# A change to a kernel

A Trainium2 kernel in Tile. Each change is traced through the code before it is run; then its result is given, and at the end why.

## The inputs

The reference program's inputs, by name, type and shape:

~~~text
L0_attn_x: float32 [2, 2048, 256]
L0_attn_ln_gamma: float32 [256]
L0_attn_ln_beta: float32 [256]
L0_attn_W_in: float32 [1024, 256]
L0_attn_conv_w: float32 [512, 1, 4]
L0_attn_conv_b: float32 [512]
L0_attn_W_out: float32 [256, 512]
L0_attn_A: float32 [16, 16]
L0_attn_Bm: float32 [16, 512]
L0_attn_Cm: float32 [16, 512]
L0_ffn_Wq: float32 [256, 512]
L0_ffn_bq: float32 [512]
L0_ffn_bn_gamma: float32 [64]
L0_ffn_bn_beta: float32 [64]
L0_ffn_sub_key0: float32 [32, 32]
L0_ffn_sub_key1: float32 [32, 32]
L0_ffn_expert_down: float32 [256, 256]
L0_ffn_expert_up: float32 [256, 256]
L1_attn_Wq: float32 [256, 256]
L1_attn_bq: float32 [256]
L1_attn_Wk: float32 [256, 256]
L1_attn_bk: float32 [256]
L1_attn_Wv: float32 [256, 256]
L1_attn_bv: float32 [256]
L1_attn_Wo: float32 [256, 256]
L1_attn_bo: float32 [256]
L1_ffn_gate_w: float32 [8, 256]
L1_ffn_gate_b: float32 [8]
L1_ffn_w1: float32 [8, 256, 1024]
L1_ffn_b1: float32 [8, 1024]
L1_ffn_w2: float32 [8, 1024, 256]
L1_ffn_b2: float32 [8, 256]
~~~

## The kernel

This version passes the check below. Parts that the changes do not touch are left out, as marked.

~~~python
from contextlib import ExitStack
import numpy as np
import concourse.bass as bass
import concourse.tile as tile
from concourse import mybir
from concourse._compat import with_exitstack
F32 = mybir.dt.float32
I32 = mybir.dt.int32
AF = mybir.ActivationFunctionType
ALU = mybir.AluOpType
AX = mybir.AxisListType
PSUM = bass.MemoryType.PSUM
DRAM = bass.MemoryType.DRAM
P = 128
B, L, D = 2, 2048, 256
T = B * L
NT = T // P
SW = 512
NST = T // SW
TPS = SW // P
SPB = L // SW
EPS = 1e-5
DI, DS, DC = 512, 16, 4
NI = DI // P
TAU = 4
NBLK = SW // TAU
PERIOD = 68.0
PLAN = dict(
# ... lines 29 to 41 left out
    largest=((67.04, 66.16, 66.17, 66.10), (79.84, 84.11, 84.91, 83.34), (87.86, 88.97, 88.20, 91.73), (116.10, 119.26, 117.05, 115.66)),
# ... lines 43 to 46 left out
    products=((82.01, 79.31), (94.08, 92.53), (114.32, 113.41), (129.20, 128.99)),
    folded=(86.64, 102.13, 120.23, 145.37), pairs_turned=(87.99, 106.94, 122.90, 148.32),
    pairs_end=(104.52, 111.04, 127.74, 150.11), up=(115.81, 155.35), up_end=(119.07, 155.73), scales=159.19,
# ... lines 50 to 55 stand in the diff
NOROW = 1.0 * 2 ** 20
NPC = 2
PH, PQ, PK = 8, 64, 32
PE_N = 256
SENT = -5.0
GONE = -1e30
AH, HD = 16, 16
# ... lines 63 to 68 stand in the diff
PP_GAMMA, PP_BETA, PP_CW, PP_CB, PP_BQ, PP_BNG, PP_BNB, PP_RB, PP_QROW, PP_B1 = 0, 2, 4, 20, 24, 28, 29, 30, 34, 38
PP_N = PP_B1 + E * NF
M_ID, M_TRI, M_ONE, M_MASK, M_AVG, M_SEL = range(6)
@with_exitstack
def layers_kernel(
    ctx: ExitStack,
# ... lines 75 to 103 left out
):
    nc = tc.nc
    V, S, G, PE = nc.vector, nc.scalar, nc.gpsimd, nc.tensor
    keep = ctx.enter_context(tc.tile_pool(name="keep", bufs=1))
# ... lines 108 to 111 left out
    mats = keep.tile([P, 6, P], F32, name="mats")
# ... lines 113 to 116 left out
    for st in range(NST):
# ... lines 118 to 122 left out
    ident = mats[:, M_ID, :]
    def col(c, n=1):
        return pp[:, c:c + n]
    buf = dram.tile([E * CAP, RW], F32, name="buf")
    res = dram.tile([T, D], F32, name="res")
    res_t = res.rearrange("(t p) d -> p t d", p=P)
    def transposed(psum_pool, src, dc, tag="tp"):
        ps = psum_pool.tile([P, SW], F32, tag=tag, name="ps_tp")
        for k in range(TPS):
            PE.transpose(ps[:, k * P:(k + 1) * P], src[:, k, dc * P:(dc + 1) * P], ident)
# ... lines 133 to 167 stand in the diff
                ps2 = c0.enter_context(tc.tile_pool(name="s_p2", bufs=2, space=PSUM))
                an = wk.tile([DS, 10, DS], F32, name="an")
                at = wk.tile([DS, 10, DS], F32, name="at")
                wx_sb = wk.tile([P, NI, D], F32, name="wx_sb")
                bt_sb = wk.tile([P, NI, DS], F32, name="bt_sb")
                nc.scalar.dma_start(an[:, 0, :], a_nat)
                nc.scalar.dma_start(at[:, 0, :], a_tr)
                nc.scalar.dma_start(wx_sb, wx_nat.rearrange("(c p) d -> p c d", p=P))
                nc.scalar.dma_start(bt_sb, bm_tr.rearrange("(c p) s -> p c s", p=P))
                nc.scalar.dma_start(wq_sb, wq0.rearrange("(c p) e -> p c e", p=P))
                nc.scalar.dma_start(w_in_sb, w_in.rearrange("(c p) e -> p c e", p=P))
                G.memset(crep, 0.0)
                for i in range(TAU):
# ... lines 181 to 198 left out
                for i in range(2):
                    xg.append(wk.tile([P, TPS, D + 1], F32, name=f"xg{i}"))
# ... lines 201 to 262 left out
                    ps = ps1.tile([P, SW], F32, tag="mm", name="ps_mm")
# ... lines 264 to 272 left out
                    ps = ps1.tile([P, SW], F32, tag="mm", name="ps_mm")
# ... lines 274 to 292 left out
                kt = wk.tile([P, P], F32, name="kt")
                k2 = wk.tile([P, 1], F32, name="k2")
# ... lines 295 to 302 left out
                ps = ps1.tile([P, SW], F32, tag="mm", name="ps_mm")
# ... lines 304 to 308 left out
                ps = ps1.tile([P, SW], F32, tag="mm", name="ps_mm")
# ... lines 310 to 319 left out
                psm = ps1.tile([P, 2 * NI], F32, tag="st", name="ps_st")
# ... lines 321 to 340 left out
                ps = ps1.tile([P, 2 * NI], F32, tag="st", name="ps_st")
# ... lines 342 to 345 left out
                V.tensor_tensor(dev, dev, dev, ALU.mult)
                V.tensor_tensor(dev, dev, mq[:, NI:], ALU.add)
                V.tensor_reduce(acc1[:, 1:2], dev, AX.X, ALU.add)
                ps = ps1.tile([P, 2 * NI], F32, tag="st", name="ps_st")
                PE.matmul(ps[:, 0:1], mats[:, M_AVG, :], acc1[:, 1:2], start=True, stop=True)
                V.tensor_scalar(acc1[:, 2:3], ps[:, 0:1], EPS, None, ALU.add)
                G.tensor_tensor(acc1[:, 2:3], acc1[:, 2:3], nhalf[:, 0:1], ALU.pow)
                V.tensor_tensor(bn_a, acc1[:, 2:3], col(PP_BNG), ALU.mult)
                V.tensor_scalar(bn_b, col(PP_BQ, NI), mean, bn_a, ALU.subtract, ALU.mult)
                V.tensor_scalar(bn_b, bn_b, col(PP_BNB), None, ALU.add)
            for n in range(E * CAP * RW // (P * ZW)):
                nc.sync.dma_start(buf_z[n], zero)
# ... lines 358 to 363 stand in the diff
                sc2.append(wk.tile([P, NG16, PK + 4], F32, name=f"sc{i}"))
# ... lines 365 to 371 stand in the diff
            def at(t, f, *args):
                start = PLAN[f.__name__]
                for n in args:
                    start = start[n]
                plan.append((t + start, len(plan), f, args))
            def mamba(st, t0):
                b = st // SPB
                rows = xr[:, st * TPS:(st + 1) * TPS, :]
                h = {}
                def once(key, pool, shape, **kw):
                    if key not in h:
                        h[key] = pool.tile(shape, F32, **kw)
                    return h[key]
                def affine(dst, src, k, bias, scale):
# ... lines 386 to 408 stand in the diff
                            PE.matmul(
                                pv[g:g + 32, 0:NBLK], bw[:, dc, :], h["xn2T"][:, dc, i::TAU],
# ... lines 411 to 427 stand in the diff
                    xp = h["xp", m]
# ... lines 429 to 463 stand in the diff
                            ps[:DS, j * d:n], pw[:, 3 * r + j - 1, :], hx[:, 0:n - j * d],
                            start=(j == 1), stop=(j == js[-1]),
                        )
                def scan_added(r):
                    d, n, hx = 4 ** r, NBLK + 1, h["hx"]
                    V.tensor_tensor(hx[:, d:], hx[:, d:], h["sm"][:DS, d:n], ALU.add)
                    if r == 3:
# ... lines 471 to 477 stand in the diff
                    )
                def states_taken():
                    h["s"] = sx[st % 2]
                    for i in range(TAU):
                        g = 32 * (TAU - 1 - i)
                        V.tensor_copy(sx[st % 2][g:g + 32, :, i], h["sm"][g:g + 32, 0:NBLK])
# ... lines 484 to 493 stand in the diff
                def y_end(m):
                    xc = h["xc"][:, m, :]
                    V.tensor_tensor(xc, h["y", m], xc, ALU.add)
                def y_gate(m):
                    xc = h["xc"][:, m, :]
                    G.tensor_tensor(xc, xc, h["sz", m], ALU.mult)
# ... lines 500 to 506 stand in the diff
                            PE.matmul(
                                ps[:, k, :], h["xc"][:, m, c0:c0 + P], w_out_sb[:, m, :],
                                start=(m == 0), stop=(m == NI - 1),
                            )
                def out_end(n):
                    V.tensor_tensor(rows[:, 2 * n:2 * n + 2, :], rows[:, 2 * n:2 * n + 2, :], h["o", n], ALU.add)
                def part(f, *args):
                    at(t0, f, *args)
# ... lines 515 to 551 left out
            xnTs = {}
            def experts(st, t0):
                tok = slice(st * SW, (st + 1) * SW)
                rows = xr[:, st * TPS:(st + 1) * TPS, :]
                h = {}
                def once(key, pool, shape, **kw):
                    if key not in h:
                        h[key] = pool.tile(shape, F32, **kw)
                    return h[key]
                def queries(m):
                    ps = h["qps", m] = ps2.tile([P, SW], F32, tag="q", name="ps_q")
                    for dc in range(2):
                        PE.matmul(
                            ps, wq_sb[:, dc, m * P:(m + 1) * P], xnTs[st][:, dc, :], start=(dc == 0), stop=(dc == 1)
# ... lines 566 to 572 stand in the diff
                def norms():
                    ps = h["psn"] = ps2.tile([P, SW], F32, tag="q", name="ps_q")
# ... lines 575 to 581 stand in the diff
                    for k in range(TPS):
                        PE.transpose(ps[:, k, :], h["nt"][:, k * P:(k + 1) * P], ident)
# ... lines 584 to 590 left out
                def gelus(ec):
                    ps = h["gps", ec] = ps2.tile([P, SW], F32, tag="q", name="ps_q")
# ... lines 593 to 612 left out
                def largest(k, n):
                    m8 = once(("m8", k), wk, [P, NG16, 8], name="m8", bufs=2)
                    for g in range(4 * n, 4 * n + 4):
                        V.max(m8[:, g, :], sc2[k % 2][:, g, 0:PK])
# ... lines 617 to 667 left out
                    ps = h["pt", k] = ps2.tile([P, 2, P], F32, tag="q", name="ps_q")
# ... lines 669 to 677 left out
                    V.tensor_tensor(cT[:, :, (k % 2) * P:(k % 2 + 1) * P], h["pt", k], h["gl"][:, :, here], ALU.mult)
# ... lines 679 to 746 left out
                        tp = h["tp"] = wk.tile([P, TPS], F32, name="tp")
# ... lines 748 to 819 left out
                part(counted)
                part(placed, 0)
# ... lines 822 to 849 stand in the diff
            NU = len(units)
            scores_of = [(qb, kt) for qb in range(SPB) for kt in range(TPS * (qb + 1))]
            SPU = len(scores_of)
            n_all = NU * SPU
            largest_of = [None] * SPU
            for qb, n in enumerate((1, 17, 21, 29)):
                for r in range(TPS - 1):
                    largest_of[n + r] = (TPS * qb + TPS - 2 - r, qb)
            rest = iter(
# ... lines 859 to 906 stand in the diff
                for i, d in enumerate((qT, kT)):
                    d[u] = held[u % 3][i]
# ... lines 909 to 958 stand in the diff
                    V.scalar_tensor_tensor(to, ps[:, 0:P], col(PP_QROW + k), to, ALU.mult, ALU.add)
            def scores(n, j):
                u, (qb, kt) = n // SPU, scores_of[n % SPU]
                c0 = max(0, kt - TPS * qb) * P
                ps = bank([P, SW])
                r = slice(32 * j, 32 * j + 32)
                PE.matmul(
# ... lines 966 to 972 stand in the diff
                        out=p[:, c0:c0 + P], in_=p[:, c0:c0 + P], pattern=[[1, P]],
                        compare_op=ALU.is_ge, fill=0.0, base=0, channel_multiplier=-1,
                    )
            def weighted(n, half):
                u, (qb, kt) = n // SPU, scores_of[n % SPU]
                b, g, z = units[u]
# ... lines 979 to 1006 stand in the diff
                    ps[:, :, :, 0:HD],
                    rd.unsqueeze(3).to_broadcast([P, TPS, 4, HD]),
                    ALU.mult,
                )
            def turned(u, qb):
                b, g, z = units[u]
                ps = bank([P, SW])
                for k in range(TPS):
                    PE.transpose(
# ... lines 1016 to 1022 stand in the diff
                t0 = b * NKT + qb * TPS + 2 * h
# ... lines 1024 to 1030 stand in the diff
                if g == NG - 1 and h == 1:
                    t0 -= 2
                    nc.sync.dma_start(res_t[:, t0:t0 + TPS, :], xr[:, t0:t0 + TPS, :])
                    nc.sync.dma_start(out_t[:, t0:t0 + TPS, :], xr[:, t0:t0 + TPS, :])
# ... lines 1035 to 1051 stand in the diff
                        after(next(n), project, 1, c, i, o)
            for u in range(NU):
                n0 = u * SPU
# ... lines 1055 to 1064 stand in the diff
                        after(n0 + (10, 21, 33, 42)[qb], turned, u, qb)
                        after(n0 + (11, 23, 36, 43)[qb], added, u, qb, 0)
                        after(n0 + (13, 25, 37, 48)[qb], added, u, qb, 1)
# ... lines 1068 to 1082 stand in the diff
                        f(*args)
                assert not more and not pt and not av
    with ExitStack() as c4:
        wa = c4.enter_context(tc.tile_pool(name="e_a", bufs=2, reuse_waits="tile"))
        wp = c4.enter_context(tc.tile_pool(name="e_w", bufs=2, reuse_waits="tile"))
        wk = c4.enter_context(tc.tile_pool(name="e_k", bufs=2, reuse_waits="tile"))
        ps2 = c4.enter_context(tc.tile_pool(name="e_p", bufs=2, space=PSUM, reuse_waits="tile"))
# ... lines 1090 to 1111 left out
        for e in range(E):
# ... lines 1113 to 1116 left out
                    ps = ps2.tile([P, SW], F32, tag="tp", name="ps_tp")
# ... lines 1118 to 1121 left out
            for f in range(NF):
# ... lines 1123 to 1129 left out
                S.activation(
                    hT[:, f, :].rearrange("p (h n) -> p h n", h=2), ps[:, :, :HC], AF.Relu,
                    bias=col(PP_B1 + e * NF + f),
# ... lines 1133 to 1152 left out
    mats = np.zeros((P, 6, P), f)
# ... lines 1154 to 1165 left out
    tab = np.zeros((SPB, P, 3, SW), f)
# ... lines 1167 to 1174 left out
    mats, small, tab = _constants()
# ... lines 1176 to 1206 left out
        w_rope=np.concatenate(rope_w, axis=1),
        wv=_by_unit(i["L1_attn_Wv"]),
        bv=_by_unit(i["L1_attn_bv"]),
        wo=_by_unit(i["L1_attn_Wo"].T).T,
# ... lines 1211 to 1213 left out
        w1=i["L1_ffn_w1"],
        w2=i["L1_ffn_w2"],
# ... lines 1216 to 1219 left out
        c_tab=tab,
# ... lines 1221 to 1225 left out
    arrays, args = {}, {}
# ... lines 1227 to 1229 left out
        args[name] = nc.dram_tensor(f"in_{name}", a.shape, mybir.dt.from_np(a.dtype), kind="ExternalInput").ap()
# ... lines 1231 to 1235 left out
~~~

## The check

Each version is built for the chip and then run in the instruction-level simulator with its race detector on. The run must end, and the outputs must be finite and agree with the reference within bounds. A version can fail by a data race, a semaphore race, a deadlock, NaN or inf, wrong values, a read of memory that it has not written, or a refusal by the build. The simulator fills memory that was never written with NaN and refuses most reads of bytes that still belong to an earlier tile. Tile gives a tile its slot at its first write; tiles of one tag take their slots in the order in which the code first writes them, while other ready work may be reordered; a deadlock over slots is found when the kernel is built.

## Change 1, to the kernel above

~~~diff
--- before.py
+++ after.py
@@ -50,6 +50,19 @@
     normalised=(161.36, 163.08, 163.81, 162.95), normalised_turned=(164.08, 165.66),
     normalised_taken=(164.36, 168.81), with_bias=193.39, gates=169.82, chosen=174.53, chosen_exp=183.41,
     counted=204.01, placed=(208.91, 210.32), sent=(216.31, 220.22, 225.45, 225.75),
+    attention=80.0,
+    filled=(81.0, 81.1, 81.2, 81.3),
+    tables=(80.1, 80.2),
+    projected=((((90.00, 91.50), (93.00, 94.50)), ((104.00, 105.50), (107.00, 108.50))),),
+    rotated=((((91.00, 92.50), (94.00, 95.50)), ((105.00, 106.50), (108.00, 109.50))),),
+    rotated_out=(((93.50, 96.50), (107.50, 110.50)),),
+    fetched=(97.50, 111.50),
+    values_begun=(((99.00,),),),
+    values_taken=(((100.00,),),),
+    searched=((122.00, 122.90, 123.80, 124.70), (126.00, 126.90, 127.80, 128.70), (130.00, 130.90, 131.80, 132.70), (134.00, 134.90, 135.80, 136.70), (138.00, 138.90, 139.80, 140.70), (142.00, 142.90, 143.80, 144.70), (146.00, 146.90, 147.80, 148.70), (150.00, 150.90, 151.80, 152.70)),
+    searched_taken=((122.45, 123.35, 124.25, 125.15), (126.45, 127.35, 128.25, 129.15), (130.45, 131.35, 132.25, 133.15), (134.45, 135.35, 136.25, 137.15), (138.45, 139.35, 140.25, 141.15), (142.45, 143.35, 144.25, 145.15), (146.45, 147.35, 148.25, 149.15), (150.45, 151.35, 152.25, 153.15)),
+    into_begun=((138.10,),),
+    into_taken=((139.30,),),
 )
 ZW = 2064
 RW = D + 2
@@ -63,6 +76,10 @@
 NG = 2
 MASKED = -1e30
 LEAD = 20
+AHEAD = 8
+BEGUN = 2
+STEP = ("s3", "q0", "s1", "q2", "w0", "s2", "q1", "s0", "q3", "w1", "p0", "p1", "p2", "p3")
+LAST = ("s3", "s1", "s2", "s0", "w0", "w1")
 E, FF, CAP = 8, 1024, 640
 NF = FF // P
 NC = CAP // P
@@ -133,35 +150,36 @@
         return ps
     with tc.tile_pool(name="xt", bufs=1) as xt:
         xnT1 = xt.tile([P, 2, T], F32, name="xnT1")
-        with ExitStack() as c1:
+        with ExitStack() as c3, ExitStack() as c2, ExitStack() as c1:
             wp = c1.enter_context(tc.tile_pool(name="l0_w", bufs=1))
-            w_in_sb = wp.tile([P, 2, 2 * DI], F32, name="w_in_sb")
-            w_out_sb = wp.tile([P, NI, D], F32, name="w_out_sb")
-            wq_sb = wp.tile([P, 2, PH * PQ], F32, name="wq_sb")
-            down_sb = wp.tile([P, 2, PE_N], F32, name="down_sb")
+            mp = c2.enter_context(tc.tile_pool(name="l0_mw", bufs=1, side="right"))
+            w_in_sb = mp.tile([P, 2, 2 * DI], F32, name="w_in_sb")
+            w_out_sb = mp.tile([P, NI, D], F32, name="w_out_sb")
+            wq_sb = mp.tile([P, 2, PH * PQ], F32, name="wq_sb")
+            down_sb = mp.tile([P, 2, PE_N], F32, name="down_sb")
             up_sb = wp.tile([P, 2, D], F32, name="up_sb")
             gate_sb = wp.tile([P, 2, E], F32, name="gate_sb")
             gb = wp.tile([P, E], F32, name="gb")
             bo_b = wp.tile([P, D], F32, name="bo_b")
-            crep = wp.tile([P, DI], F32, name="crep")
-            bw = wp.tile([P, 2, 32], F32, name="bw")
-            lt = wp.tile([P, P], F32, name="lt")
-            tt = wp.tile([DS, TAU, 32], F32, name="tt")
-            pw = wp.tile([DS, 12, DS], F32, name="pw")
-            dg = wp.tile([P, NPC, DC, P], F32, name="dg")
+            crep = mp.tile([P, DI], F32, name="crep")
+            bw = mp.tile([P, 2, 32], F32, name="bw")
+            lt = mp.tile([P, P], F32, name="lt")
+            tt = mp.tile([DS, TAU, 32], F32, name="tt")
+            pw = mp.tile([DS, 12, DS], F32, name="pw")
+            dg = mp.tile([P, NPC, DC, P], F32, name="dg")
             kb = wp.tile([P, P], F32, name="kb")
             bn_a = wp.tile([P, 1], F32, name="bn_a")
             bn_b = wp.tile([P, NI], F32, name="bn_b")
             cnt = [wp.tile([P, TPS, E], F32, name=f"cnt{i}") for i in range(2)]
-            s1 = wp.tile([P, NT], F32, name="s1")
-            b1 = wp.tile([P, NT], F32, name="b1")
-            s1p = wp.tile([P, NT], F32, name="s1p")
-            s2 = wp.tile([P, NT], F32, name="s2")
-            b2n = wp.tile([P, NT], F32, name="b2n")
+            s1 = mp.tile([P, NT], F32, name="s1")
+            b1 = mp.tile([P, NT], F32, name="b1")
+            s1p = mp.tile([P, NT], F32, name="s1p")
+            s2 = mp.tile([P, NT], F32, name="s2")
+            b2n = mp.tile([P, NT], F32, name="b2n")
             halo, carry = [], []
             for b in range(B):
-                halo.append(wp.tile([P, NI, DC - 1], F32, name=f"halo{b}"))
-                carry.append(wp.tile([DS, 1], F32, name=f"carry{b}"))
+                halo.append(mp.tile([P, NI, DC - 1], F32, name=f"halo{b}"))
+                carry.append(mp.tile([DS, 1], F32, name=f"carry{b}"))
             with ExitStack() as c0:
                 wk = c0.enter_context(tc.tile_pool(name="s_k", bufs=1))
                 ps1 = c0.enter_context(tc.tile_pool(name="s_p1", bufs=1, space=PSUM))
@@ -358,6 +376,9 @@
             wk = c1.enter_context(tc.tile_pool(name="l0_k", bufs=1))
             ps1 = c1.enter_context(tc.tile_pool(name="l0_p1", bufs=1, space=PSUM))
             ps2 = c1.enter_context(tc.tile_pool(name="l0_p2", bufs=2, space=PSUM))
+            mk = c2.enter_context(tc.tile_pool(name="l0_mk", bufs=1, side="right"))
+            mp1 = c2.enter_context(tc.tile_pool(name="l0_mp1", bufs=1, space=PSUM, side="right"))
+            mp2 = c2.enter_context(tc.tile_pool(name="l0_mp2", bufs=2, space=PSUM, side="right"))
             NG16 = PH * 2
             sc2 = []
             for i in range(2):
@@ -365,7 +386,7 @@
                 G.memset(sc2[i], SENT)
             sx = []
             for i in range(2):
-                sx.append(wk.tile([P, NBLK, TAU], F32, name=f"sx{i}"))
+                sx.append(mk.tile([P, NBLK, TAU], F32, name=f"sx{i}"))
                 G.memset(sx[i], 0.0)
             ones32 = mats[:, M_SEL, 0:32]
             plan = []
@@ -386,23 +407,23 @@
                     t = st * TPS + k
                     S.activation(dst[:, k, :], src[:, k, :], AF.Identity, bias=bias[:, t:t + 1], scale=scale[:, t:t + 1])
                 def rows_twice(k):
-                    x = once("xn2", wk, [P, TPS, D], tag="xn", name="xn2")
+                    x = once("xn2", mk, [P, TPS, D], tag="xn", name="xn2")
                     affine(x, rows, k, b2n, s2)
                 def rows_twice_turned(dc):
                     h["tp"] = transposed(ps1, h["xn2"], dc)
                 def rows_twice_taken(dc):
                     S.activation(
-                        once("xn2T", wk, [P, 2, SW], name="xn2T")[:, dc, :], h["tp"], AF.Identity, bias=col(PP_BETA + dc), scale=col(PP_GAMMA + dc)
+                        once("xn2T", mk, [P, 2, SW], name="xn2T")[:, dc, :], h["tp"], AF.Identity, bias=col(PP_BETA + dc), scale=col(PP_GAMMA + dc)
                     )
                 def rows_once(k):
-                    affine(once("xn", wk, [P, TPS, D], tag="xn", name="xn"), rows, k, b1, s1)
+                    affine(once("xn", mk, [P, TPS, D], tag="xn", name="xn"), rows, k, b1, s1)
                 def rows_once_turned(dc):
                     h["tp"] = transposed(ps1, h["xn"], dc)
                 def rows_once_taken(dc):
-                    xnTs[st] = once("xnT", wk, [P, 2, SW], name="xnT")
+                    xnTs[st] = once("xnT", mk, [P, 2, SW], name="xnT")
                     S.copy(xnTs[st][:, dc, :], h["tp"])
                 def inputs():
-                    pv = h["pv"] = ps1.tile([P, SW], F32, tag="sm", name="ps_v")
+                    pv = h["pv"] = mp1.tile([P, SW], F32, tag="sm", name="ps_v")
                     for dc in range(2):
                         for i in range(TAU):
                             g = 32 * (TAU - 1 - i)
@@ -411,17 +432,17 @@
                                 start=(dc == 0), stop=(dc == 1),
                             )
                 def inputs_taken():
-                    h["v"] = wk.tile([P, NBLK], F32, name="v_sb")
+                    h["v"] = mk.tile([P, NBLK], F32, name="v_sb")
                     V.tensor_copy(h["v"], h["pv"][:, 0:NBLK])
                 def proj(m):
-                    ps = ps2.tile([P, SW], F32, tag="mm", name="ps_mm")
+                    ps = mp2.tile([P, SW], F32, tag="mm", name="ps_mm")
                     for dc in range(2):
                         PE.matmul(
                             ps, w_in_sb[:, dc, m * P:(m + 1) * P], h["xn2T"][:, dc], start=(dc == 0), stop=(dc == 1)
                         )
                     return ps
                 def x_part(m):
-                    xp = h["xp", m] = wk.tile([P, DC - 1 + SW], F32, name="xp", bufs=2)
+                    xp = h["xp", m] = mk.tile([P, DC - 1 + SW], F32, name="xp", bufs=2)
                     h["xps", m] = proj(m)
                     S.copy(xp[:, 0:DC - 1], halo[b][:, m, :])
                 def x_taken(m):
@@ -429,35 +450,35 @@
                     S.copy(xp[:, DC - 1:], h["xps", m])
                     S.copy(halo[b][:, m, :], xp[:, SW:])
                 def conv_pe(m):
-                    ps = h["cp", m] = ps1.tile([P, SW], F32, tag="y", name="ps_c")
+                    ps = h["cp", m] = mp1.tile([P, SW], F32, tag="y", name="ps_c")
                     xp = h["xp", m]
                     for k in range(DC):
                         PE.matmul(ps, dg[:, m, k, :], xp[:, k:k + SW], start=(k == 0), stop=(k == DC - 1))
                 def conv_pe_gate(m):
-                    xc = once("xc", wk, [P, NI, SW], name="xc")
+                    xc = once("xc", mk, [P, NI, SW], name="xc")
                     S.activation(xc[:, m, :], h["cp", m], AF.Silu, bias=col(PP_CB + m))
                 def conv_dve(m, k):
                     w = PP_CW + DC * m
                     xp = h["xp", m]
                     if k == 0:
-                        acc = h["acc", m] = ps1.tile([P, SW], F32, tag="y", name="ps_c")
+                        acc = h["acc", m] = mp1.tile([P, SW], F32, tag="y", name="ps_c")
                         V.tensor_scalar(acc, xp[:, DC - 1:], col(w + DC - 1), col(PP_CB + m), ALU.mult, ALU.add)
                     else:
                         acc = h["acc", m]
                         V.scalar_tensor_tensor(acc, xp[:, k - 1:k - 1 + SW], col(w + k - 1), acc, ALU.mult, ALU.add)
                 def conv_dve_gate(m):
-                    xc = once("xc", wk, [P, NI, SW], name="xc")
+                    xc = once("xc", mk, [P, NI, SW], name="xc")
                     S.activation(xc[:, m, :], h["acc", m], AF.Silu)
                 def ends():
-                    h["sm"] = ps1.tile([P, SW], F32, tag="sm", name="ps_e")
+                    h["sm"] = mp1.tile([P, SW], F32, tag="sm", name="ps_e")
                     PE.matmul(h["sm"][:DS, 0:NBLK], lt[:, 0:DS], h["v"], start=True, stop=True)
                 def ends_taken():
-                    hx = h["hx"] = wk.tile([DS, NBLK + 1], F32, name="hx")
+                    hx = h["hx"] = mk.tile([DS, NBLK + 1], F32, name="hx")
                     V.tensor_copy(hx[:, 0:1], carry[b])
                     V.tensor_copy(hx[:, 1:], h["sm"][:DS, 0:NBLK])
                 def scan_round(r):
                     d, n, hx = 4 ** r, NBLK + 1, h["hx"]
-                    ps = h["sm"] = ps1.tile([P, SW], F32, tag="sm", name="ps_h")
+                    ps = h["sm"] = mp1.tile([P, SW], F32, tag="sm", name="ps_h")
                     js = [j for j in (1, 2, 3) if j * d < n]
                     for j in js:
                         PE.matmul(
@@ -471,7 +492,7 @@
                         V.tensor_copy(carry[b], hx[:, NBLK:])
                 def states():
                     hx = h["hx"]
-                    ps = h["sm"] = ps1.tile([P, SW], F32, tag="sm", name="ps_s")
+                    ps = h["sm"] = mp1.tile([P, SW], F32, tag="sm", name="ps_s")
                     PE.matmul(ps[:, 0:NBLK], lt, h["v"], start=True, stop=False)
                     PE.matmul(
                         ps[:, 0:NBLK], tt.rearrange("p a b -> p (a b)"), hx[:, 0:NBLK], start=False, stop=True
@@ -484,10 +505,10 @@
                 def z_part(m):
                     h["zps", m] = proj(NI + m)
                 def z_gate(m):
-                    h["sz", m] = wk.tile([P, SW], F32, name="sz", bufs=2)
+                    h["sz", m] = mk.tile([P, SW], F32, name="sz", bufs=2)
                     S.activation(h["sz", m], h["zps", m], AF.Sigmoid)
                 def y_part(m):
-                    ps = h["y", m] = ps1.tile([P, SW], F32, tag="y", name="ps_y")
+                    ps = h["y", m] = mp1.tile([P, SW], F32, tag="y", name="ps_y")
                     PE.matmul(
                         ps, crep[:, m * P:(m + 1) * P], h["s"].rearrange("p k i -> p (k i)"), start=True, stop=True
                     )
@@ -500,7 +521,7 @@
                 def rows_sum(k):
                     affine(rows, rows, k, b1, s1p)
                 def out(n):
-                    ps = h["o", n] = ps2.tile([P, 2, D], F32, tag="mm", name="ps_o")
+                    ps = h["o", n] = mp2.tile([P, 2, D], F32, tag="mm", name="ps_o")
                     for k in range(2):
                         c0 = (2 * n + k) * P
                         for m in range(NI):
@@ -566,7 +587,7 @@
                         )
                 def queries_taken(m):
                     ps = h["qps", m]
-                    h["sq", m] = wk.tile([P, SW], F32, name="sq", bufs=4)
+                    h["sq", m] = mk.tile([P, SW], F32, name="sq", bufs=4)
                     S.activation(h["sq", m], ps, AF.Square, bias=bn_b[:, m:m + 1], scale=bn_a)
                     qn = once("qn", wk, [P, NI, SW], name="qn", bufs=2)
                     S.activation(qn[:, m, :], ps, AF.Identity, bias=bn_b[:, m:m + 1], scale=bn_a)
@@ -575,7 +596,7 @@
                     for m in range(NI):
                         PE.matmul(ps[32 * m:32 * m + 32, :], ones32, h.pop(("sq", m)), start=True, stop=True)
                 def norms_root():
-                    h["nt"] = wk.tile([P, SW], F32, name="nt")
+                    h["nt"] = mk.tile([P, SW], F32, name="nt")
                     S.activation(h["nt"], h["psn"], AF.Sqrt)
                 def norms_turned():
                     ps = h["psn"] = ps1.tile([P, TPS, P], F32, tag="ms", name="ps_ms")
@@ -822,28 +843,6 @@
                 part(placed, 1)
                 for k in range(TPS):
                     part(sent, k)
-            for st in range(NST):
-                mamba(st, st * PERIOD)
-                experts(st, st * PERIOD)
-            ET = mybir.EngineType
-            with tc.manual_schedule(engines={ET.PE, ET.DVE, ET.Activation, ET.Pool}):
-                for t, n, f, args in sorted(plan, key=lambda p: p[:2]):
-                    f(*args)
-        with ExitStack() as c3:
-            wp = c3.enter_context(tc.tile_pool(name="a_w", bufs=1))
-            wk = c3.enter_context(tc.tile_pool(name="a_k", bufs=1))
-            ps_m = c3.enter_context(tc.tile_pool(name="a_m", bufs=7, space=PSUM))
-            ps1 = c3.enter_context(tc.tile_pool(name="a_1", bufs=1, space=PSUM))
-            wr_sb = wp.tile([P, 2, 4, P], F32, name="wr_sb")
-            wv_sb = wp.tile([P, 2, D], F32, name="wv_sb")
-            wo_sb = wp.tile([P, NG, D], F32, name="wo_sb")
-            bv_b = wp.tile([P, D], F32, name="bv_b")
-            nc.sync.dma_start(
-                wr_sb.rearrange("p c k m -> p c (k m)"), w_rope.rearrange("(c p) m -> p c m", p=P)
-            )
-            nc.sync.dma_start(wv_sb, wv.rearrange("(c p) m -> p c m", p=P))
-            nc.sync.dma_start(bv_b, bv.partition_broadcast(P))
-            nc.sync.dma_start(wo_sb, wo.rearrange("(g p) m -> p g m", p=P))
             NKT = L // P
             VW = 8 * (HD + 1) + 15
             units = [(b, g, z) for b in range(B) for g in range(NG) for z in range(2)]
@@ -859,48 +858,93 @@
                 [(TPS * qb + r, kc) for qb in range(SPB) for r in range(TPS) for kc in range(qb + (r == TPS - 1))]
             )
             largest_of = [c or next(rest) for c in largest_of]
+            first_of = [(TPS * qb + r, kc) for qb in range(SPB) for r in range(TPS) for kc in range(qb + 1)]
             qT, kT, mx, left, av, pt = {}, {}, {}, {}, {}, {}
-            av_sb, ctx_sb, cT, rope = {}, {}, {}, {}
+            av_sb, ctx_sb, cT, rope, a = {}, {}, {}, {}, {}
             def bank(shape):
-                return ps_m.tile(shape, F32, tag="p1", name="ps_p1")
+                n = a["banks"]
+                a["banks"] += 1
+                pool = "m" if "m2" not in a or n % 7 < 3 else "m2"
+                return a[pool].tile(shape, F32, tag="p1", name="ps_p1")
             qk_d = dram.tile([B, 2, 2, P, L], F32, name="qk_d")
-            held = [[wp.tile([P, L], F32, name=f"{rows}{n}") for rows in ("qT", "kT")] for n in range(3)]
+            held, vas = {}, {}
+            def attention():
+                c2.close()
+                w = a["w"] = c3.enter_context(tc.tile_pool(name="a_w", bufs=1, side="right", reuse_waits="tile"))
+                a["k"] = c3.enter_context(tc.tile_pool(name="a_k", bufs=1, side="right", reuse_waits="tile"))
+                a["m"] = c3.enter_context(tc.tile_pool(name="a_m", bufs=3, space=PSUM, side="right", reuse_waits="tile"))
+                a["1"] = c3.enter_context(tc.tile_pool(name="a_1", bufs=1, space=PSUM, side="right", reuse_waits="tile"))
+                a["banks"] = 0
+                a["wr"] = w.tile([P, 2, 4, P], F32, name="wr_sb")
+                a["wv"] = w.tile([P, 2, D], F32, name="wv_sb")
+                a["bv"] = w.tile([P, D], F32, name="bv_b")
+                a["mask"] = w.tile([P, SW], F32, name="mask_w")
+                a["pads"] = [w.tile([P, P], F32, name=f"mpad{i}") for i in range(2)]
+                held[0] = [w.tile([P, L], F32, name=f"{rows}0") for rows in ("qT", "kT")]
+                vas[0] = w.tile([P, NKT, VW], F32, name="va0")
+                nc.sync.dma_start(
+                    a["wr"].rearrange("p c k m -> p c (k m)"), w_rope.rearrange("(c p) m -> p c m", p=P)
+                )
+                nc.sync.dma_start(a["wv"], wv.rearrange("(c p) m -> p c m", p=P))
+                nc.sync.dma_start(a["bv"], bv.partition_broadcast(P))
+            def filled(n):
+                if n < 2:
+                    G.memset(held[0][n], float(n))
+                elif n == 2:
+                    for m in a["pads"]:
+                        G.memset(m, 0.0)
+                    G.memset(a["mask"], 0.0)
+                    G.tensor_copy(a["mask"][:, SW - P:], mats[:, M_MASK, :])
+                else:
+                    G.memset(vas[0], 1.0)
+            def attention_rest():
+                w = a["w2"] = c3.enter_context(tc.tile_pool(name="a_w2", bufs=1, reuse_waits="tile"))
+                a["k2"] = c3.enter_context(tc.tile_pool(name="a_k2", bufs=1, reuse_waits="tile"))
+                a["m2"] = c3.enter_context(tc.tile_pool(name="a_m2", bufs=4, space=PSUM, reuse_waits="tile"))
+                a["banks"] = 0
+                a["wo"] = w.tile([P, NG, D], F32, name="wo_sb")
+                nc.sync.dma_start(a["wo"], wo.rearrange("(g p) m -> p g m", p=P))
+                for n in (1, 2):
+                    held[n] = [w.tile([P, L], F32, name=f"{rows}{n}") for rows in ("qT", "kT")]
+                vas[1] = w.tile([P, NKT, VW], F32, name="va1")
             def prepared(n):
                 G.memset(held[n][0], 0.0)
                 G.memset(held[n][1], 1.0)
             def cleared(u):
                 G.memset(held[u % 3][0], 0.0)
-            prepared(0)
-            mpads = [wp.tile([P, P], F32, name=f"mpad{i}") for i in range(2)]
-            for m in mpads:
-                G.memset(m, 0.0)
-            mask_w = wp.tile([P, SW], F32, name="mask_w")
-            G.memset(mask_w, 0.0)
-            G.tensor_copy(mask_w[:, SW - P:], mats[:, M_MASK, :])
-            vas = [wp.tile([P, NKT, VW], F32, name=f"va{i}") for i in range(2)]
-            G.memset(vas[0], 1.0)
-            va = {(b, g): vas[(b * NG + g) % 2] for b in range(B) for g in range(NG)}
+            def ones_filled():
+                G.memset(vas[1], 1.0)
+            def va_of(b, g):
+                return vas[(b * NG + g) % 2]
+            def tables(c):
+                a["tab", c] = a["k"].tile([P, 3, SW], F32, name="tab")
+                nc.sync.dma_start(a["tab", c], c_tab[c])
+            def projected(b, c, i, o):
+                tok = slice(b * L + c * SW, b * L + (c + 1) * SW)
+                ps = a["ps", b, c, i, o] = bank([P, SW])
+                for dc in range(2):
+                    PE.matmul(ps, a["wr"][:, dc, 2 * i + o, :], xnT1[:, dc, tok], start=(dc == 0), stop=(dc == 1))
+            def rotated(b, c, i, o):
+                tab = a["tab", c]
+                bias = col(PP_RB + 2 * i + o)
+                both = a.pop(("ps", b, c, i, o)).unsqueeze(1).to_broadcast([P, 2, SW])
+                if o == 0:
+                    rope[i] = a["k"].tile([P, 2, SW], F32, name="rot", bufs=2)
+                    V.scalar_tensor_tensor(rope[i], both, bias, tab[:, 0:2, :], ALU.add, ALU.mult)
+                else:
+                    a["t2"] = a["k"].tile([P, 2, SW], F32, name="t2")
+                    V.scalar_tensor_tensor(a["t2"], both, bias, tab[:, 1:3, :], ALU.add, ALU.mult)
+            def rotated_out(b, c, i):
+                here = slice(c * SW, (c + 1) * SW)
+                G.tensor_tensor(rope[i], rope[i], a["t2"], ALU.subtract)
+                nc.sync.dma_start(qk_d[b, i].rearrange("z p l -> p z l")[:, :, here], rope[i])
             def project(b, c, i, o):
-                here = slice(c * SW, (c + 1) * SW)
-                tok = slice(b * L + c * SW, b * L + (c + 1) * SW)
                 if (i, o) == (0, 0):
-                    rope["tab"] = wk.tile([P, 3, SW], F32, name="tab")
-                    nc.sync.dma_start(rope["tab"], c_tab[c])
-                tab = rope["tab"]
-                ps = bank([P, SW])
-                for dc in range(2):
-                    PE.matmul(ps, wr_sb[:, dc, 2 * i + o, :], xnT1[:, dc, tok], start=(dc == 0), stop=(dc == 1))
-                bias = col(PP_RB + 2 * i + o)
-                both = ps.unsqueeze(1).to_broadcast([P, 2, SW])
-                if o == 0:
-                    rope["rot"] = wk.tile([P, 2, SW], F32, name="rot", bufs=2)
-                    V.scalar_tensor_tensor(rope["rot"], both, bias, tab[:, 0:2, :], ALU.add, ALU.mult)
-                else:
-                    rot = rope["rot"]
-                    t2 = wk.tile([P, 2, SW], F32, name="t2")
-                    V.scalar_tensor_tensor(t2, both, bias, tab[:, 1:3, :], ALU.add, ALU.mult)
-                    G.tensor_tensor(rot, rot, t2, ALU.subtract)
-                    nc.sync.dma_start(qk_d[b, i].rearrange("z p l -> p z l")[:, :, here], rot)
+                    tables(c)
+                projected(b, c, i, o)
+                rotated(b, c, i, o)
+                if o:
+                    rotated_out(b, c, i)
             def fetch(u, c0, c1):
                 b, g, z = units[u]
                 here = slice(c0 * SW, c1 * SW)
@@ -909,50 +953,70 @@
                     for j in range(4):
                         r = (4 * g + j) * HD
                         nc.sync.dma_start(d[u][32 * j:32 * j + HD, here], qk_d[b, i, z, r:r + HD, here])
+            def fetched(c):
+                fetch(0, c, c + 1)
             def values(b, g, c):
-                ps = bank([P, TPS, P])
+                values_begun(b, g, c)
+                values_taken(b, g, c)
+            def values_begun(b, g, c):
+                ps = a["vps", b, g, c] = bank([P, TPS, P])
                 for k in range(TPS):
                     c0 = b * L + c * SW + k * P
                     for dc in range(2):
                         PE.matmul(
-                            ps[:, k, :], xnT1[:, dc, c0:c0 + P], wv_sb[:, dc, g * P:(g + 1) * P],
+                            ps[:, k, :], xnT1[:, dc, c0:c0 + P], a["wv"][:, dc, g * P:(g + 1) * P],
                             start=(dc == 0), stop=(dc == 1),
                         )
-                va_h = va[b, g][:, :, 0:8 * (HD + 1)].rearrange("p k (h c) -> p k h c", c=HD + 1)
+            def values_taken(b, g, c):
+                ps = a.pop(("vps", b, g, c))
+                va_h = va_of(b, g)[:, :, 0:8 * (HD + 1)].rearrange("p k (h c) -> p k h c", c=HD + 1)
                 V.tensor_tensor(
                     va_h[:, c * TPS:(c + 1) * TPS, :, 0:HD],
                     ps.rearrange("p k (h d) -> p k h d", d=HD),
-                    bv_b[:, g * P:(g + 1) * P].rearrange("p (h d) -> p h d", d=HD)
+                    a["bv"][:, g * P:(g + 1) * P].rearrange("p (h d) -> p h d", d=HD)
                     .unsqueeze(1).to_broadcast([P, TPS, 8, HD]),
                     ALU.add,
                 )
             def largest(n, j):
-                u, (qt, kc) = n // SPU, largest_of[n % SPU]
+                searched(n, j)
+                searched_taken(n, j)
+            def searched(n, j):
+                u, (qt, kc) = n // SPU, (largest_of if n >= SPU else first_of)[n % SPU]
                 nk = qt // TPS + 1
                 if (u, qt) not in mx:
-                    mx[u, qt] = wk.tile([P, 4, SPB], F32, name="mx", bufs=12)
+                    mx[u, qt] = a["k"].tile([P, 4, SPB], F32, name="mx", bufs=12)
                     left[u, qt] = 4 * nk
                 w = SW if kc < nk - 1 else (qt % TPS + 1) * P
                 r = slice(32 * j, 32 * j + 32)
-                ps = bank([P, SW])
+                ps = a["sps", n, j] = bank([P, SW])
                 PE.matmul(
                     ps[:, :w], qT[u][r, qt * P:(qt + 1) * P], kT[u][r, kc * SW:kc * SW + w], start=True, stop=True
                 )
+            def searched_taken(n, j):
+                u, (qt, kc) = n // SPU, (largest_of if n >= SPU else first_of)[n % SPU]
+                nk = qt // TPS + 1
+                w = SW if kc < nk - 1 else (qt % TPS + 1) * P
+                ps = a.pop(("sps", n, j))
                 to = mx[u, qt][:, j, kc:kc + 1]
                 if kc == nk - 1:
                     V.tensor_tensor_reduce(
-                        out=ps[:, :w], in0=ps[:, :w], in1=mask_w[:, SW - w:], scale=1.0, scalar=2 * MASKED,
+                        out=ps[:, :w], in0=ps[:, :w], in1=a["mask"][:, SW - w:], scale=1.0, scalar=2 * MASKED,
                         op0=ALU.add, op1=ALU.max, accum_out=to,
                     )
                 else:
                     V.tensor_reduce(to, ps[:, :w], AX.X, ALU.max)
                 left[u, qt] -= 1
                 if not left[u, qt]:
-                    m = mpads[(u * SPB + qt // TPS) % 2].rearrange("p (j r) -> p j r", r=32)
+                    m = a["pads"][(u * SPB + qt // TPS) % 2].rearrange("p (j r) -> p j r", r=32)
                     V.tensor_reduce(m[:, :, HD + qt % TPS], mx.pop((u, qt))[:, :, :nk], AX.X, ALU.max, negate=True)
             def into_queries(u, qb):
-                ps = bank([P, SW])
-                PE.transpose(ps[:, 0:P], mpads[(u * SPB + qb) % 2], ident)
+                into_begun(u, qb)
+                into_taken(u, qb)
+            def into_begun(u, qb):
+                ps = a["mps", u, qb] = bank([P, SW])
+                PE.transpose(ps[:, 0:P], a["pads"][(u * SPB + qb) % 2], ident)
+            def into_taken(u, qb):
+                ps = a.pop(("mps", u, qb))
                 for k in range(TPS):
                     c0 = qb * SW + k * P
                     to = qT[u][:, c0:c0 + P]
@@ -966,7 +1030,7 @@
                     ps[:, c0:], kT[u][r, kt * P:(kt + 1) * P], qT[u][r, qb * SW + c0:(qb + 1) * SW],
                     start=True, stop=True,
                 )
-                p = pt[n, j] = wk.tile([P, SW], F32, name="pt", bufs=8)
+                p = pt[n, j] = a["k"].tile([P, SW], F32, name="pt", bufs=8)
                 S.activation(p[:, c0:], ps[:, c0:], AF.Exp, scale=HD ** -0.5)
                 if kt >= TPS * qb:
                     G.affine_select(
@@ -979,28 +1043,28 @@
                 lo = max(half * SW // 2, (kt - TPS * qb) * P)
                 hi = (half + 1) * SW // 2
                 if kt == half == 0:
-                    av[u, qb] = ps1.tile([P, SW], F32, tag="av", name="ps_av")
+                    av[u, qb] = a["1"].tile([P, SW], F32, tag="av", name="ps_av")
                 for j in range(4):
                     v0 = (4 * z + j) * (HD + 1)
                     if lo < hi:
                         PE.matmul(
-                            av[u, qb][32 * j:32 * j + 32, lo:hi], va[b, g][:, kt, v0:v0 + 32], pt[n, j][:, lo:hi],
+                            av[u, qb][32 * j:32 * j + 32, lo:hi], va_of(b, g)[:, kt, v0:v0 + 32], pt[n, j][:, lo:hi],
                             start=(kt == half == 0), stop=(kt == TPS * qb + 2 * half + 1), skip_group_check=True,
                         )
                     if half:
                         del pt[n, j]
             def taken(u, qb):
-                av_sb[u, qb] = wk.tile([P, SW], F32, name="av_sb", bufs=2)
-                S.copy(av_sb[u, qb], av.pop((u, qb)))
+                av_sb[u, qb] = a["k2"].tile([P, SW], F32, name="av_sb", bufs=2)
+                (S.copy if u < NU - 1 or qb == 0 else V.tensor_copy)(av_sb[u, qb], av.pop((u, qb)))
             def divided(u, qb):
                 b, g, z = units[u]
                 if z == 0 and qb == 0:
-                    ctx_sb[b, g] = wk.tile([P, NKT, 2, 4 * HD], F32, name="ctx_sb")
-                a = av_sb.pop((u, qb))
+                    ctx_sb[b, g] = a["k2"].tile([P, NKT, 2, 4 * HD], F32, name="ctx_sb")
+                src = av_sb.pop((u, qb))
                 ps = bank([P, TPS, 4, 32])
                 for k in range(TPS):
-                    PE.transpose(ps[:, k].rearrange("p j r -> p (j r)"), a[:, k * P:(k + 1) * P], ident)
-                rd = wk.tile([P, TPS, 4], F32, name="rd", bufs=2)
+                    PE.transpose(ps[:, k].rearrange("p j r -> p (j r)"), src[:, k * P:(k + 1) * P], ident)
+                rd = a["k2"].tile([P, TPS, 4], F32, name="rd", bufs=2)
                 V.reciprocal(rd, ps[:, :, :, HD])
                 V.tensor_tensor(
                     ctx_sb[b, g][:, qb * TPS:(qb + 1) * TPS, z, :].rearrange("p k (j d) -> p k j d", d=HD),
@@ -1016,7 +1080,7 @@
                         ps[:, k * P:(k + 1) * P],
                         ctx_sb[b, g][:, qb * TPS + k].rearrange("p z d -> p (z d)"), ident,
                     )
-                cT[u, qb] = wk.tile([P, SW], F32, name="cT")
+                cT[u, qb] = a["k2"].tile([P, SW], F32, name="cT")
                 S.copy(cT[u, qb], ps)
             def added(u, qb, h):
                 b, g, z = units[u]
@@ -1024,7 +1088,7 @@
                 ps = bank([P, 2, D])
                 for k in range(2):
                     PE.matmul(
-                        ps[:, k, :], cT[u, qb][:, (2 * h + k) * P:(2 * h + k + 1) * P], wo_sb[:, g, :],
+                        ps[:, k, :], cT[u, qb][:, (2 * h + k) * P:(2 * h + k + 1) * P], a["wo"][:, g, :],
                         start=True, stop=True,
                     )
                 V.tensor_tensor(xr[:, t0:t0 + 2, :], xr[:, t0:t0 + 2, :], ps, ALU.add)
@@ -1035,17 +1099,17 @@
             more = {}
             def after(step, f, *args):
                 more.setdefault(step, []).append((f, args))
-            first = -LEAD - 1
-            for c, step in enumerate((first, first + 1, first + 5, first + 15)):
-                for i in range(2):
-                    for o in range(2):
-                        after(step, project, 0, c, i, o)
-                after(step, fetch, 0, c, c + 1)
-                after(step + 2, values, 0, 0, c)
             for n in (1, 2):
-                after(first + 6 + 2 * n, prepared, n)
-            after(first + 12, G.memset, vas[1], 1.0)
-            n = iter((3, 7, 12, 16, 22, 26, 28, 31, 38, 42, 46, 54, 58, 63, 72, 93))
+                after(2 * n, prepared, n)
+            after(8, ones_filled)
+            for c in range(1, SPB):
+                if c >= BEGUN:
+                    for i in range(2):
+                        for o in range(2):
+                            after((0, 0, 0, 4)[c], project, 0, c, i, o)
+                    after((0, 0, 0, 4)[c], fetched, c)
+                after((0, 1, 6, 14)[c], values, 0, 0, c)
+            n = iter((16, 22, 26, 28, 31, 38, 42, 46, 54, 58, 63, 67, 72, 79, 86, 93))
             for c in range(SPB):
                 for i in range(2):
                     for o in range(2):
@@ -1055,10 +1119,11 @@
                 if u >= 3:
                     after(n0 - 2 * SPU + 9, cleared, u)
                 if u:
-                    after(max(n0 - SPU - LEAD + 16, 0) if u < 3 else n0 - 2 * SPU + 16, fetch, u, 0, SPB)
+                    after(max(n0 - SPU - LEAD + 16, 10) if u < 3 else n0 - 2 * SPU + 16, fetch, u, 0, SPB)
                 for qb in range(SPB):
                     end = n0 + TPS * (qb + 1) * (qb + 2) // 2
-                    after(n0 + (-16, 2, 4, 22)[qb], into_queries, u, qb)
+                    if u:
+                        after(n0 + (-16, 2, 4, 22)[qb], into_queries, u, qb)
                     after(end, taken, u, qb)
                     after(n0 + (8, 15, 29, 41)[qb], divided, u, qb)
                     if units[u][2] == 1:
@@ -1068,15 +1133,51 @@
             for k in range(1, B * NG):
                 for c in range(SPB):
                     after((k - 1) * 2 * SPU + (21, 22, 42, 62)[c], values, k // NG, k % NG, c)
+            def searches(n):
+                return min(n_all, n + LEAD, AHEAD + (3 * n + 1) // 2)
+            for qb in range(1, SPB):
+                need = TPS * (qb + 1) * (qb + 2) // 2
+                after(next(n for n in range(n_all) if searches(n + 1) >= need), into_queries, 0, qb)
+            for st in range(NST):
+                mamba(st, st * PERIOD)
+                experts(st, st * PERIOD)
+            def begin(f, *args):
+                at((NST - 1) * PERIOD, f, *args)
+            begin(attention)
+            for n in range(4):
+                begin(filled, n)
+            for c in range(BEGUN):
+                begin(tables, c)
+                for i in range(2):
+                    for o in range(2):
+                        begin(projected, 0, c, i, o)
+                        begin(rotated, 0, c, i, o)
+                    begin(rotated_out, 0, c, i)
+                begin(fetched, c)
+            begin(values_begun, 0, 0, 0)
+            begin(values_taken, 0, 0, 0)
+            for n in range(AHEAD):
+                for j in range(4):
+                    begin(searched, n, j)
+                    begin(searched_taken, n, j)
+            begin(into_begun, 0, 0)
+            begin(into_taken, 0, 0)
             ET = mybir.EngineType
             with tc.manual_schedule(engines={ET.PE, ET.DVE, ET.Activation, ET.Pool}):
-                for n in range(first, n_all + 10):
-                    for what in ("s3", "q0", "s1", "q2", "w0", "s2", "q1", "s0", "q3", "w1"):
+                for t, n, f, args in sorted(plan, key=lambda p: p[:2]):
+                    f(*args)
+                c1.close()
+                attention_rest()
+                for n in range(n_all + 10):
+                    more_searches = searches(n + 1) - searches(n) if n < n_all else 0
+                    for what in STEP if n < n_all - LEAD else LAST:
                         j = int(what[1])
-                        if what[0] == "s" and 0 <= n < n_all:
+                        if what[0] == "s" and n < n_all:
                             scores(n, j)
-                        if what[0] == "q" and 0 <= n + LEAD < n_all:
-                            largest(n + LEAD, j)
+                        if what[0] == "q" and more_searches > 0:
+                            largest(searches(n), j)
+                        if what[0] == "p" and more_searches > 1:
+                            largest(searches(n) + 1, j)
                         if what[0] == "w" and 0 < n <= n_all:
                             weighted(n - 1, j)
                     for f, args in sorted(more.pop(n, ()), key=lambda m: m[0] is not taken):
~~~

### Trace

**Step 1, hunks in order.**
- PLAN gets start times for the attention opening. AHEAD=8, BEGUN=2, STEP and LAST are new.
- Weights and state used by `mamba` move from `wp` to `mp` (right side, stack `c2`). `wq_sb` and `down_sb` move as well.
- `mk`, `mp1` and `mp2` appear on the right. Tags "sm", "y", "mm", "xn", "xn2T", "xnT", "xp", "xc", "hx", "sz", "sx", "sq" and "nt" move there.
- The plan run moves after the attention definitions. `attention()` closes `c2` and opens right pools; `attention_rest()` opens left pools after `c1.close()`.
- `project`, `values`, `largest` and `into_queries` are split into a PE half and a reading half.
- The step loop starts at 0, with a variable search lead from `searches(n)`.

**Step 2, plan indexing.** `at` indexes PLAN by args. `projected[0][0][0]` is (90.00, 91.50) and `projected[0][1][1]` is (107.00, 108.50), so depth b, c, i, o fits. `rotated_out[0][1]` is (107.50, 110.50); `fetched[1]` is 111.50; `values_begun[0][0][0]` is 99.00; `searched` has 8 rows of 4, for n under 8; `into_begun[0][0]` is 138.10. `experts` has its own `largest(k, n)`, which shadows the outer one, so PLAN `largest` is not mixed up.

**Step 3, PSUM.** Printed layer-0 tags afterwards: left "tp" 1, "ms" 1 and "q" 2 make 4 banks. Right "sm" 1, "y" 1 and "mm" 2 make 4. After `c2.close()` the right holds `a_m` 3 + `a_1` 1 = 4. After `c1.close()`, `a_m2` adds 4 on the left, giving 8, the chip's number of banks. Tags in left-out expert lines are not seen.

**Step 4, is anything on the right used after 476+80?** `c2.close()` runs at plan time 80.0 of the last tile. Printed later work is `largest` (to 119.26), which reads `sc2` from left `wk`, then `products`, `up`, `gates` and `sent`. `queries` reads `wq_sb` and `xnTs[st]`, and feeds the scores whose search starts at 66.10, so at least those precede 80. The starts of `gelus`, `norms_turned` and the `mamba` parts stand in left-out lines; no printed line places one past 80. Old and new bytes overlap, so first writes wait on the old tiles; with `reuse_waits="tile"` each new tile waits only for the users of its own bytes.

**Step 5, right-side space.** Old: weights 27,456 B (18,432 for the four matrices, 9,024 for the rest) plus `mk` 44,128 B = 71,584 B. New: `a_w` 4096+2048+1024+2048+1024+16384+9664 = 36,288; `a_k` 6144+8192+4096+768+16384 = 35,584; sum 71,872 B. Growth is 288 B. The left total cannot be formed. Later, with `a_w2` and `a_k2`, the tiles are those the old attention pools held.

**Step 6, `tab` with one slot.** `tables(0)` at 80.1 and `tables(1)` at 80.2 both write tag "tab" with bufs=1, while tab 0 is read until `rotated(0,0,1,1)` at 95.50. Does this lock? The second DMA needs tab 0's release, which needs four DVE reads. Those need `wr`, `xnT1`, banks, two "rot" slots and one "t2". The "t2" slot is freed by the Pool subtract at 93.50. None needs a sync DMA after the second table. SP is outside `engines={ET.PE, ET.DVE, ET.Activation, ET.Pool}`, and even SP in code order would hold only its own queue. For c=1, "rot" needs the c=0 stores, which depend on nothing from c=1. No cycle closes.

**Step 7, banks across split halves.** Projection holds one bank at a time: 90.00/91.00, 91.50/92.50. Values: 99/100. Search: 122.00/122.45, next 122.90. Around the transpose: search (4,0) 138.00–138.45, `into_begun` 138.10, search (4,1) 138.90–139.35, `into_taken` 139.30. At most two are live of three. Later every bank is begun and read inside one function, and `a["banks"]` modulo 7 spreads them 3 and 4.

**Step 8, data before searches.** `filled(0)` and `filled(1)` write qT zeros and kT ones at 81.0 and 81.1, matching `prepared`. Chunks 0 and 1 are fetched at 97.50 and 111.50. `first_of` begins (0,0),(1,0),(2,0),(3,0),(4,0),(4,1),(5,0),(5,1): chunks 0 and 1 only. Rows 0–3 finish at 137.15, before the transpose of pad 0 at 138.10; the pads were zeroed at 81.2. `xnT1` for tokens under 1024 comes from tiles 0 and 1, last at 68+168.81, far below 556.

**Step 9, `searches`.** searches(0)=8, (1)=10, (2)=11, (3)=13. Step 0 does searches 8 and 9 by the q and p entries; step 1 does 10; step 2 does 11 and 12. At 24 both bounds give 44; beyond that n+20 rules, one per step. At 299 the last search, 319, is done; from 300 LAST has none. No index is skipped.
Chunk 2 is first needed by search 12, step 2; fetched after step 0. Chunk 3 is needed by search 24 at step 10; fetched after step 4.

**Step 10, maxima into queries, unit 0.** Needs 12, 24 and 40 give steps 2, 10 and 20; scores of qb 1, 2, 3 start at 4, 12, 24. Could a pad be overwritten first? Pad 1 is rewritten for qb 3 from search 27, after step 2; pad 0 for unit 1 from search 40, after step 10. Unit 1, qb 0 is transposed after step 24, when 45 searches are done, covering indices 40–43. Each order holds.

**Step 11, the rest of the loop.** `values(0,0,c)` at 1, 6, 14 precedes weighting of kt 4, 8, 12 at steps 9, 21, 37. `ones_filled` at 8 precedes values for g=1 at 21. `fetch(1)` at 10 follows `prepared(1)` at 2 and chunk 3's store at 4; its searches start at step 20. The sixteen `project(1,…)` steps end at 93; `fetch(4)` is at 96. "pt" holds two steps of four, eight slots, also under LAST, where the deletion is in w1. The last `added` is at 328, under 330, so `more` empties.

**Step 12, operands.** `V.tensor_copy` from PSUM to SBUF in `taken` is legal for VectorE. `src` replaces the local `a`, which would have hidden the dictionary. `va_of` gives the old mapping.

**Step 13, weighing.** No printed line breaks. The riskiest new access is the reuse of the right-hand bytes at 80.0, closed by Tile's waits on the old tiles, with the printed later work on left pools. Residual risks are hidden start times past 80 and SBUF space on the left. The forecast is a pass.

Verdict before the run: it passes the check (chance of passing: 73 in 100).

### Result

The version passed the check.

## Why change 1 passed

A near version produced NaN or inf:

~~~text
NonfiniteError: qk_d_632 has 16384 nan elements, 50%
~~~

From that version to this one:

~~~diff
--- before.py
+++ after.py
@@ -1102,5 +1102,17 @@
             for n in (1, 2):
                 after(2 * n, prepared, n)
-            after(6, lambda: G.memset(vas[1], 1.0))
+            after(8, ones_filled)
+            for c in range(1, SPB):
+                if c >= BEGUN:
+                    for i in range(2):
+                        for o in range(2):
+                            after((0, 0, 0, 4)[c], project, 0, c, i, o)
+                    after((0, 0, 0, 4)[c], fetched, c)
+                after((0, 1, 6, 14)[c], values, 0, 0, c)
+            n = iter((16, 22, 26, 28, 31, 38, 42, 46, 54, 58, 63, 67, 72, 79, 86, 93))
+            for c in range(SPB):
+                for i in range(2):
+                    for o in range(2):
+                        after(next(n), project, 1, c, i, o)
             for u in range(NU):
                 n0 = u * SPU
~~~

The easiest place to break was the handover of batch 0's projection. The plan prepares only `for c in range(BEGUN)`, chunks 0 and 1, and the step loop must supply chunks 2 and 3 before unit 1 fetches all four. The added line `after((0, 0, 0, 4)[c], project, 0, c, i, o)` does so at steps 0 and 4. `fetch, u, 0, SPB` for unit 1 is due at `max(n0 - SPU - LEAD + 16, 10)`, which is max(-4, 10) = 10.

The near version lacked that loop. One fetch for one `j` in unit 1 reads 16 rows of 2048 columns from `qk_d`, 32768 elements. With columns 1024 to 2047 unwritten, 16384 are NaN: exactly the message's count and 50%. The message does not name the read, so unit 1 is likely rather than stated. A fetch from batch 1, whose projections were missing too, would be wholly NaN.

The rule comes from the checker as described: memory never written holds NaN. The code then orders each store before its fetch in the step schedule. The restored block also brings `fetched` for unit 0's chunks 2 and 3, and `values` for chunks 1 to 3. The other large risk, new pools on the bytes freed by `c2.close()`, rests on Tile's waits on the old tiles there.

The trace in hindsight. The forecast was right. Steps 9 and 11 decided it: chunks 2 and 3 are projected at steps 0 and 4, before the fetch at 10.

Step 11 is false in "its searches start at step 20". searches(20) = 38 and searches(21) = 40, so step 20 runs searches 38 and 39 of unit 0; search 40, unit 1's first, runs at step 21. The order still holds.

Step 4 rested partly on left-out lines for `gelus`, `norms_turned` and the `mamba` start times, and the left-side space in step 5 was never formed. The pass settles both for the build and the simulator: the space fitted and no released tile was misused there. Behaviour on a chip is not run.

To carry over. When work is split between an early plan and a later step loop, list every chunk each part produces, and check that together they cover every range a later fetch reads, each issued in the code before that fetch.
